# A change to a kernel

A Trainium2 kernel in raw Bass. Each change is traced through the code before it is run; then its result is given, and at the end why.

## The inputs

The reference program's inputs, by name, type and shape:

~~~text
x: float32 [32, 128, 128]
ctx_1024: float32 [32, 128, 128]
L0_xattn_Wq: float32 [128, 128]
L0_xattn_Wk: float32 [128, 128]
L0_xattn_Wv: float32 [128, 128]
L0_xattn_Wo: float32 [128, 128]
L0_ffn_norm_weight: float32 [128]
L0_ffn_router_w: float32 [8, 128]
L0_ffn_sw1: float32 [128, 512]
L0_ffn_sb1: float32 [512]
L0_ffn_sw2: float32 [512, 128]
L0_ffn_sb2: float32 [128]
L0_ffn_ew1: float32 [8, 128, 512]
L0_ffn_eb1: float32 [8, 512]
L0_ffn_ew2: float32 [8, 512, 128]
L0_ffn_eb2: float32 [8, 128]
L1_xattn_w_q: float32 [128, 128]
L1_xattn_w_k: float32 [128, 128]
L1_xattn_w_v: float32 [128, 128]
L1_xattn_w_o: float32 [128, 128]
L1_ffn_Wg: float32 [8, 128]
L1_ffn_ln_scale: float32 [8, 128]
L1_ffn_ln_bias: float32 [8, 128]
L1_ffn_W1: float32 [8, 128, 32]
L1_ffn_b1: float32 [8, 32]
L1_ffn_W2: float32 [8, 32, 128]
L1_ffn_b2: float32 [8, 128]
~~~

## The kernel

This version passes the check below. Parts that the changes do not touch are left out, as marked.

~~~python
from contextlib import ExitStack
import numpy as np
import concourse.bass as bass
from concourse import mybir
P = 128
B = 32
H, D = 16, 8
BLK = 8
GB = 4
G = B // GB
GT = GB * P
E0, HID = 8, 512
NE = E0 + 1
HB = HID // P
E1, H1 = 8, 32
NB1 = E1 * H1 // P
SLOTS = 3
YG = 8
WARM = 10
SCALES_AT = (0, 16, 28, 32)
EARLY_STATS = 22
V_COLS = 2 * (D + 1)
V_HALF = BLK * V_COLS + D + 1
Q_TERMS = (0, 0, 0, 1, 1, 2)
K_TERMS = (0, 1, 2, 0, 1, 0)
TILE = P // 2
SCORE_ROWS = TILE - 2
STACKS = 2 * len(Q_TERMS)
MAX_ROWS = 2 * 2 * BLK
CHUNK = 4
HALF = B // 2
HBLK = (2 * HALF * P + E0 * (P - 1)) // P
HCHUNK = -(-HBLK // CHUNK)
HSLOT = HCHUNK * CHUNK
NBLK, NCHUNK, NSLOT = 2 * HBLK, 2 * HCHUNK, 2 * HSLOT
CHUNKS_IN = 3
CHUNKS_OUT = 2
SCALE = float(1.0 / np.sqrt(np.float32(D)))
EPS_LN, EPS_RMS, EPS_TOP = 1e-5, 1e-8, 1e-6
ALU = mybir.AluOpType
ACT = mybir.ActivationFunctionType
F32 = mybir.dt.float32
BF16 = mybir.dt.bfloat16
F32R = mybir.dt.float32r
U32 = mybir.dt.uint32
AX = mybir.AxisListType.X
def wait(eng, sem, value):
    if not (isinstance(value, int) and value <= 0):
        eng.wait_ge(sem, value)
def slot_of(k):
    return k // HBLK * HSLOT + k % HBLK
def chunk_blocks(c):
    first = c // HCHUNK * HBLK
    return first + CHUNK * (c % HCHUNK), first + min(CHUNK * (c % HCHUNK + 1), HBLK)
class Stage:
    pass
class Kernel:
    def __init__(self, nc, ins, out):
        self.nc, self.ins, self.out = nc, ins, out
        self.ctx = ExitStack()
        self.open_sems = []
    def sb(self, name, shape, dtype=F32):
        return self.ctx.enter_context(self.nc.sbuf_tensor(name, shape, dtype))
    def sem(self, name):
        self.open_sems.append(self.nc.alloc_semaphore(name=name))
        return self.open_sems[-1]
    def renew_semaphores(self):
        self.nc.clear_and_free_semaphores(self.open_sems)
        self.open_sems = []
        self.nc.all_engine_barrier()
    def sems(self, prefix, names):
        return {n: self.sem(f"{prefix}_{n}") for n in names.split()}
    def build(self):
        nc = self.nc
        with self.ctx:
            self.x = self.sb("x", [P, B, P])
            sc = self.sb("scratch", [P, 8 * GT])[:]
            self.c_in = sc[:, 0:2 * GT].rearrange("p (r n) -> p r n", r=2)
            self.cT = sc[:, 2 * GT:4 * GT].rearrange("p (r n) -> p r n", r=2)
            self.xT = sc[:, 4 * GT:6 * GT].rearrange("p (r n) -> p r n", r=2)
            self.xn = sc[:, 6 * GT:7 * GT]
            self.hat = sc[:, 7 * GT:8 * GT]
            self.x_norm = sc.rearrange("p (b t) -> p b t", b=B)
            self.temp = self.sb("temp", [P, 8, GT])
# ... lines 85 to 88 left out
            self.q_stack = self.sb("q_stack", [P, SLOTS, BLK * GT], BF16)
            self.k_stack = self.sb("k_stack", [P, SLOTS, BLK * GT], BF16)
            self.one_rows = self.sb("one_rows", [P, 2], BF16)
            self.nmT = self.sb("nmT", [MAX_ROWS, 2, P], BF16)
# ... lines 93 to 95 left out
            self.xs = nc.dram_tensor("xs", (NSLOT * P, P), F32)
# ... lines 97 to 113 left out
    def consts(self):
# ... lines 115 to 118 left out
        with nc.Block() as block:
            @block.gpsimd
            def _(pool):
# ... lines 122 to 129 left out
                nc.gpsimd.tensor_tensor(pair[:], self.ident[:, SCORE_ROWS:TILE], self.ident[:, TILE + SCORE_ROWS:P],
# ... lines 131 to 162 left out
    def attention(self, l):
        nc, ps = self.nc, self.psum
        rope = l == 0
        s = self.sems(f"a{l}", """w_in stats mv veps rstd xn xn_tr c_tr xT cT mm_q mm_k v_mm
            t1_q t2_q rot_q t1_k t2_k rot_k high_q high_k rest_q rest_k mid_q mid_k low_q low_k v_out
            zeroed p1 negmax nm_zero split_high split nm_tr nm_out
            p2 exps v_zero v_st pv u_out u_tr den y y_tr yT o_mm x_add routed0 routed""")
        x_in = [self.sem(f"a{l}_x_in{g}") for g in range(G)]
        c_in = [self.sem(f"a{l}_c_in{r}") for r in range(2)]
        stacked = [self.sem(f"a{l}_stacked{r}") for r in range(SLOTS)]
        gathered = [self.sem(f"a{l}_gathered{r}") for r in range(YG)]
        nm_sent = [self.sem(f"a{l}_nm_sent{r}") for r in range(2)]
        cleared = [self.sem(f"a{l}_cleared{r}") for r in range(SLOTS)] if l == 0 else None
        C_AT, V_AT, K_AT, Q_AT, X_AT = (-4, -1, -2, 0, -2) if rope else (-4, -1, -2, 4, 2)
        STAT_AT, NORM_AT = (-9, -4) if rope else (-6, -1)
        HIGH_AT = 3 if rope else 1
        MID_AT = 4 if rope else 2
        LATE = 22 if rope else 26
        GATHER = 20
        FIRST = -17
        with ExitStack() as local:
            def sb(name, shape, dtype=F32):
                return local.enter_context(nc.sbuf_tensor(f"a{l}_{name}", shape, dtype))
            v_all = sb("v", [P, B, P])
            parts = [sb(f"{n}_parts", [P, 2, 3, GT], BF16) for n in "qk"]
            q_stack, k_stack, nmT = self.q_stack, self.k_stack, self.nmT
# ... lines 189 to 192 left out
            negmax = sb("negmax", [P, 2, 2, BLK])
# ... lines 194 to 196 left out
            v_par = v_st[:].rearrange("p r (n x) -> p r n x", n=2)[:, :, :, 0:BLK * V_COLS]
            v_heads = v_par.rearrange("p r n (m c) -> p r n m c", c=V_COLS)
            u = sb("u", [P, 2, P])
            rden = sb("rden", [P, BLK, 2])
            y = sb("y", [P, P])
            yT = sb("yT", [P, P])
            yg = sb("yg", [P, YG, 2, P]) if l == 1 else None
            t2 = [sb(f"t2_{n}", [P, GT]) for n in "qk"] if rope else None
            rot = [sb(f"rot_{n}", [P, GT]) for n in "qk"] if rope else None
            rest = [sb(f"rest_{n}", [P, GT]) for n in "qk"]
            if l == 1:
                self.ffn1_buffers(sb)
            w_q, w_qs, w_k, w_ks, w_v, w_o = (self.attn_w[:, n] for n in range(6))
            weights = ((w_q, w_qs), (w_k, w_ks))
            cos4 = self.rope_t[:, 0:1].to_broadcast([P, GB, P])
            sin4 = self.rope_t[:, 1:2].to_broadcast([P, GB, P])
            pt = self.temp[:].rearrange("p (r h a) (b t) -> p r h a b t", r=2, h=2, b=4)
            P1_BANK, P2_BANK, A_BANK, B_BANK, PV_BANK, TAIL_BANK = 0, 2, 4, 5, 6, 7
            nm_psum = ps[:, PV_BANK].bitcast(BF16)[:, 4 * P:5 * P]
            sums = ps[:, TAIL_BANK, 0:2 * P].rearrange("p (m c) -> p m c", c=32)[:, :, 0:V_COLS].rearrange(
                "p m (n d) -> p m n d", n=2)
            y_heads = y[:].rearrange("p (n m d) -> p m n d", n=2, m=BLK)
            zero_word = self.zero[:].to_broadcast([P, BLK * GT // 2])
            one_word = self.one_rows[:].bitcast(F32).to_broadcast([P, BLK * GT // 2])
            qk = "qk"
            def four(ap):
                return ap.rearrange("p (b t) -> p b t", b=GB)
            def at(t, offset, first=0):
                g, j = (t - offset) // GB + 2, (t - offset) % GB
                return g if j == first and 0 <= g < G else None
            def p1_bank(b, unit):
                return A_BANK if b >= LATE and unit == 1 else P1_BANK
            def ring(g):
                return g % SLOTS, g // SLOTS + 1
            with nc.Block() as block:
                @block.sync
                def _(sp):
                    def load_c(g):
                        wait(sp, s["c_tr"], g - 1)
                        sp.dma_start(four(self.c_in[:, g % 2]), self.ins["ctx"][:, bass.ts(g, GB)],
                                     ).then_inc(c_in[g % 2], 16)
                    if l == 0:
                        sp.dma_start(self.x[:, 0:GB], self.ins["x"][:, 0:GB]).then_inc(x_in[0], 16)
                    load_c(0)
                    sp.dma_start(self.attn_w[:], self.ins[f"attn_w{l}"]).then_inc(s["w_in"], 16)
                    if rope:
                        sp.dma_start(self.rope_t[:], self.ins["rope"]).then_inc(s["w_in"], 16)
                    load_c(1)
                    if l == 1:
                        self.ffn1_load(sp)
                    if l == 0:
                        for g in range(1, G):
                            sp.dma_start(self.x[:, bass.ts(g, GB)], self.ins["x"][:, bass.ts(g, GB)],
                                         ).then_inc(x_in[g], 16)
                    def stack(g, w, part):
                        slot = g % SLOTS
                        sp.wait_ge(s[("high_", "mid_", "low_")[part] + qk[w]], g + 1)
                        if part == 0 and w == 1:
                            if l == 0:
                                sp.wait_ge(cleared[slot], 2)
                            wait(sp, s["p2"], 2 * GB * (g - SLOTS + 1))
                        for t in range(len(Q_TERMS)):
                            if (Q_TERMS, K_TERMS)[w][t] != part:
# ... lines 260 to 271 stand in the diff
                def _(pool):
                    nc.gpsimd.memset(nm_cols[:], 0.0).then_inc(s["nm_zero"], 1)
                    nc.gpsimd.memset(v_st[:], 0.0).then_inc(s["v_zero"], 1)
                    pool.wait_ge(s["v_zero"], 1)
                    pool.wait_ge(s["nm_zero"], 1)
                    for r in range(2):
                        nc.gpsimd.memset(v_heads[:, r, :, :, D:D + 1], 1.0).then_inc(s["v_st"], 1)
                    def gather(b):
                        wait(pool, s["routed"], b - HALF - YG + 1)
                        for n in range(2):
                            pool.indirect_dma_start(yg[:, b % YG, n], None, self.ys[:],
                                                    bass.IndirectOffsetOnAxis(self.slots[:, b, n:n + 1], 0),
                                                    ).then_inc(gathered[b % YG], 16)
                    def inverse_std(g):
                        pool.wait_ge(s["mv"], GB * (g + 1))
                        nc.gpsimd.tensor_scalar(veps[:, g % 2], mv[:, g % 2, :, 1], EPS_LN, None, ALU.add).then_inc(s["veps"], 1)
                        pool.wait_ge(s["veps"], g + 1)
                        wait(pool, s["xn"], 2 * (g - 1))
                        nc.gpsimd.tensor_tensor(rstd[:, g % 2], veps[:, g % 2], self.half[:, 0:GB], ALU.pow).then_inc(s["rstd"], 1)
                    def rotate(w, g):
                        n = qk[w]
                        pool.wait_ge(s["t1_" + n], g + 1)
                        pool.wait_ge(s["t2_" + n], g + 1)
                        nc.gpsimd.tensor_tensor(rot[w][:], rot[w][:], t2[w][:], ALU.add).then_inc(s["rot_" + n], 1)
                    def remainder(w, g):
                        n = qk[w]
                        pool.wait_ge(s["high_" + n], g + 1)
                        wait(pool, s["low_" + n], g)
                        nc.gpsimd.tensor_tensor(rest[w][:], rot[w][:], parts[w][:, g % 2, 0], ALU.subtract,
                                                ).then_inc(s["rest_" + n], 1)
                    def low(w, g):
                        n = qk[w]
                        pool.wait_ge(s["mid_" + n], g + 1)
                        nc.gpsimd.tensor_tensor(parts[w][:, g % 2, 2], rest[w][:], parts[w][:, g % 2, 1], ALU.subtract,
                                                ).then_inc(s["low_" + n], 1)
                    def values(b):
                        pool.wait_ge(s["v_out"], b // GB + 1)
                        if b == 0:
                            pool.wait_ge(s["v_st"], 2)
                        wait(pool, s["pv"], 2 * (b - 1))
                        nc.gpsimd.tensor_copy(v_heads[:, b % 2, :, :, 0:D],
                                              v_all[:, b].rearrange("p (n m d) -> p n m d", n=2, d=D),
                                              ).then_inc(s["v_st"], 1)
                    def split(b):
                        r = b % 2
                        pool.wait_ge(s["negmax"], 2 * b + 2)
                        wait(pool, s["nm_tr"], b - 1)
                        nc.gpsimd.tensor_copy(nm_parts[:, r, :, 0], negmax[:, r]).then_inc(s["split_high"], 1)
                        pool.wait_ge(s["split_high"], b + 1)
                        nc.gpsimd.tensor_tensor(nm_parts[:, r, :, 1], negmax[:, r], nm_parts[:, r, :, 0],
                                                ALU.subtract).then_inc(s["split"], 1)
                    if l == 0:
                        nc.gpsimd.memset(q_stack[:, 2].bitcast(F32), 0.0).then_inc(cleared[2], 1)
                    for t in range(FIRST, B + 2):
                        if 0 <= t - 1 < B:
                            split(t - 1)
                        if 0 <= t - 2 < B:
                            values(t - 2)
                        for w, offset in ((1, K_AT), (0, Q_AT)):
                            g = at(t, offset + 2)
                            if rope and g is not None:
                                rotate(w, g)
                            g = at(t, offset + HIGH_AT)
                            if rope and g is not None:
                                remainder(w, g)
                            g = at(t, offset + MID_AT)
                            if g is not None:
                                low(w, g)
                        g = at(t, STAT_AT + 3)
                        if g is not None:
                            inverse_std(g)
                        if l == 1 and HALF <= t + GATHER < B:
                            gather(t + GATHER)
                        if l == 1 and t == 0:
                            self.ffn1_weights_pool(pool)
                    if l == 0:
                        self.inverse_scales(pool, 0)
                        self.inverse_scales(pool, 1)
                    if l == 1:
                        self.ffn1_pool(pool)
                @block.scalar
                def _(act):
                    def copy_c(g):
                        act.wait_ge(s["c_tr"], g + 1)
                        wait(act, s["v_mm"], g - 1)
                        wait(act, s["mm_k"], (2 if rope else 1) * (g - 1))
                        nc.scalar.activation(self.cT[:, g % 2], ps[:, B_BANK], ACT.Copy).then_inc(s["cT"], 1)
                    def copy_x(g):
                        act.wait_ge(s["xn_tr"], g + 1)
                        wait(act, s["mm_q"], (2 if rope else 1) * (g - 1))
                        nc.scalar.activation(self.xT[:, g % 2], ps[:, B_BANK], ACT.Copy).then_inc(s["xT"], 1)
                    def copy_v(g):
                        act.wait_ge(s["v_mm"], g + 1)
                        nc.scalar.activation(v_all[:, bass.ts(g, GB)], four(ps[:, B_BANK]), ACT.Copy).then_inc(s["v_out"], 1)
                    def high(w, g):
                        n = qk[w]
                        act.wait_ge(s[("rot_" if rope else "mm_") + n], g + 1)
                        if g >= 2:
                            slot, turns = ring(g - 2)
                            act.wait_ge(stacked[slot], 16 * STACKS * turns)
                        nc.scalar.activation(parts[w][:, g % 2, 0], rot[w][:] if rope else ps[:, A_BANK],
                                             ACT.Copy).then_inc(s["high_" + n], 1)
                    def middle(w, g):
                        n = qk[w]
                        act.wait_ge(s["rest_" + n], g + 1)
                        nc.scalar.activation(parts[w][:, g % 2, 1], rest[w][:], ACT.Copy).then_inc(s["mid_" + n], 1)
                    def exp(b, half):
                        act.wait_ge(s["p2"], 2 * b + half + 1)
                        wait(act, s["pv"], 2 * (b - 2) + half + 1)
                        nc.scalar.activation(pt[:, b % 2, half].rearrange("p a b t -> p a (b t)"),
                                             ps[:, P2_BANK:P2_BANK + 2], ACT.Exp, scale=SCALE).then_inc(s["exps"], 1)
                    def copy_u(b):
                        act.wait_ge(s["pv"], 2 * b + 2)
                        wait(act, s["u_tr"], b)
                        nc.scalar.activation(u[:].rearrange("p a t -> p (a t)"), ps[:, PV_BANK, 0:2 * P], ACT.Copy,
                                             ).then_inc(s["u_out"], 1)
                    def copy_nm(b):
                        r = b % 2
# ... lines 390 to 403 stand in the diff
                        nc.scalar.activation(yT[:], ps[:, TAIL_BANK, 0:P], ACT.Copy).then_inc(s["yT"], 1)
                    if l == 0:
                        for slot in range(2):
                            nc.scalar.activation(q_stack[:, slot].bitcast(F32), zero_word, ACT.Copy,
                                                 ).then_inc(cleared[slot], 1)
                        nc.scalar.activation(k_stack[:, 1].bitcast(F32), one_word, ACT.Copy).then_inc(cleared[1], 1)
                    for t in range(FIRST, B + 4):
                        if 0 <= t - 3 < B:
                            exp(t - 3, 1)
                        if 0 <= t - 1 < B:
                            copy_nm(t - 1)
                        for w, offset in ((1, K_AT), (0, Q_AT)):
                            g = at(t, offset + HIGH_AT)
                            if g is not None:
                                high(w, g)
                            g = at(t, offset + MID_AT)
                            if g is not None:
                                middle(w, g)
                        for piece, offset in ((copy_c, C_AT), (copy_v, V_AT), (copy_x, X_AT)):
# ... lines 423 to 430 stand in the diff
                            copy_u(t - 3)
                        if 0 <= t - 4 < B:
                            copy_yT(t - 4)
                        n = NSLOT * GB // B
                        if l == 0 and t >= 0 and t % GB == 1 and t < B:
                            rows = self.xs[:].rearrange("(c p) d -> p c d", p=P)
                            act.dma_start(rows[:, bass.ts(t // GB, n)], self.zeros[:].unsqueeze(1).to_broadcast([P, n, P]),
                                          ).then_inc(self.cleared_rows, 16)
                        if l == 1 and t == 4:
                            self.ffn1_weights_act(act)
                    if l == 1:
                        self.ffn1_act(act, B_BANK, A_BANK, P1_BANK, PV_BANK)
                @block.vector
                def _(dve):
                    def routed(b):
                        dve.wait_ge(gathered[b % YG], 32 * ((b - HALF) // YG + 1))
                        nc.vector.scalar_tensor_tensor(self.x[:, b], yg[:, b % YG, 0], self.gates[:, b, 0:1],
                                                       self.x[:, b], ALU.mult, ALU.add).then_inc(s["routed0"], 1)
                    def routed_second(b):
                        dve.wait_ge(s["routed0"], b - HALF + 1)
                        nc.vector.scalar_tensor_tensor(self.x[:, b], yg[:, b % YG, 1], self.gates[:, b, 1:2],
                                                       self.x[:, b], ALU.mult, ALU.add).then_inc(s["routed"], 1)
                    def statistics(g, j):
                        b = GB * g + j
                        if l == 0:
                            dve.wait_ge(x_in[g], 16)
                        elif b >= HALF:
                            routed(b)
                            routed_second(b)
                            dve.wait_ge(s["routed"], b - HALF + 1)
                        nc.vector.bn_stats(bn[:, g % 2, j], self.x[:, b]).then_inc(s["stats"], 1)
                        dve.wait_ge(s["stats"], b + 1)
                        wait(dve, s["rstd"], g - 1)
                        wait(dve, s["xn"], 2 * (g - 1))
                        nc.vector.bn_aggr(mv[:, g % 2, j], bn[:, g % 2, j]).then_inc(s["mv"], 1)
                    def norm(g, half):
                        dve.wait_ge(s["mv"], GB * (g + 1))
                        dve.wait_ge(s["rstd"], g + 1)
                        wait(dve, s["xn_tr"], g)
                        for j in (2 * half, 2 * half + 1):
                            last = nc.vector.tensor_scalar(self.xn[:, j * P:(j + 1) * P], self.x[:, GB * g + j],
                                                           mv[:, g % 2, j, 0:1], rstd[:, g % 2, j:j + 1], ALU.subtract, ALU.mult)
                        last.then_inc(s["xn"], 1)
                    def rotate(w, g):
                        n = qk[w]
                        dve.wait_ge(s["mm_" + n], 2 * g + 1)
                        wait(dve, s["high_" + n], g)
                        wait(dve, s["rest_" + n], g)
                        nc.vector.tensor_tensor(four(rot[w][:]), four(ps[:, A_BANK]), cos4, ALU.mult,
                                                ).then_inc(s["t1_" + n], 1)
                    def rotate_swapped(w, g):
                        n = qk[w]
                        dve.wait_ge(s["mm_" + n], 2 * g + 2)
                        wait(dve, s["rot_" + n], g)
                        nc.vector.tensor_tensor(four(t2[w][:]), four(ps[:, A_BANK]), sin4, ALU.mult,
                                                ).then_inc(s["t2_" + n], 1)
                    def remainder(w, g):
                        n = qk[w]
                        dve.wait_ge(s["high_" + n], g + 1)
                        wait(dve, s["low_" + n], g)
                        nc.vector.tensor_tensor(rest[w][:], ps[:, A_BANK], parts[w][:, g % 2, 0], ALU.subtract,
# ... lines 492 to 504 left out
                    def normalise(b):
# ... lines 506 to 509 left out
                        nc.vector.tensor_tensor(y_heads, sums[:, :, :, 0:D], rden[:].unsqueeze(3).to_broadcast([P, BLK, 2, D]),
                                                ALU.mult).then_inc(s["y"], 1)
                    nc.vector.memset(ps[:, PV_BANK], 0.0).then_inc(s["zeroed"], 1)
                    if l == 0:
                        for slot in (0, 2):
                            nc.vector.tensor_copy(k_stack[:, slot].bitcast(F32), one_word).then_inc(cleared[slot], 1)
# ... lines 516 to 519 left out
                    for t in range(FIRST, B + 4):
# ... lines 521 to 524 left out
                        for j in range(GB):
                            g = at(t, STAT_AT + j)
                            if g is not None:
                                statistics(g, j)
                        for half in range(2):
                            g = at(t, NORM_AT + half)
                            if g is not None:
# ... lines 532 to 534 left out
                        for w, offset in ((1, K_AT), (0, Q_AT)):
                            g = at(t, offset)
                            if rope and g is not None:
                                rotate(w, g)
                            g = at(t, offset + 1)
                            if g is not None:
# ... lines 541 to 560 left out
                def _(pe):
                    def a_free(t):
                        for w, offset in ((1, K_AT), (0, Q_AT)):
                            g = at(t, offset)
                            if g is not None:
                                pe.wait_ge(s[("t1_" if rope else "rest_") + qk[w]], g + 1)
                            g = at(t, offset + 1)
                            if rope and g is not None:
                                pe.wait_ge(s["t2_" + qk[w]], g + 1)
                    def b_free(t):
                        for done, offset in (("cT", C_AT), ("v_out", V_AT), ("xT", X_AT)):
                            g = at(t, offset)
                            if g is not None:
# ... lines 574 to 590 left out
                    def cols(stack, b, blk, par, rows):
                        c0 = blk * GT + b % GB * P
                        return stack[TILE * par:TILE * par + rows, b // GB % SLOTS, c0:c0 + P]
                    def p1(b, unit):
# ... lines 595 to 603 left out
                        for j in range(4):
                            for par in range(2):
                                blk = 4 * unit + j
                                last = nc.tensor.matmul(ps[:, bank + par, bass.ts(j, P)],
                                                        cols(q_stack, b, blk, par, SCORE_ROWS),
                                                        cols(k_stack, b, blk, par, SCORE_ROWS),
                                                        start=True, stop=True, tile_position=(TILE * par, 0))
                        last.then_inc(s["p1"], 1)
                    def p2(b, half):
                        pe.wait_ge(nm_sent[b % 2], 32 * (b // 2 + 1))
                        wait(pe, s["exps"], 2 * b + half)
                        for j in range(4):
                            for par in range(2):
                                blk = 4 * half + j
                                last = nc.tensor.matmul(ps[:, P2_BANK + par, bass.ts(j, P)],
                                                        cols(k_stack, b, blk, par, TILE),
                                                        cols(q_stack, b, blk, par, TILE),
                                                        start=True, stop=True, tile_position=(TILE * par, 0))
                        last.then_inc(s["p2"], 1)
                    def pv(b, half):
                        if half == 0:
                            pe.wait_ge(s["v_st"], b + 3)
                            wait(pe, s["u_out"], b)
                            pe.wait_ge(s["nm_out"], min(b + 3, B))
# ... lines 628 to 635 left out
                    def transpose_nm(b):
                        pe.wait_ge(s["split"], b + 1)
                        wait(pe, s["u_out"], b - 2)
                        wait(pe, s["nm_out"], b)
# ... lines 640 to 655 left out
                    for t in range(FIRST, B + 4):
# ... lines 657 to 664 left out
                        if 0 <= t - 3 < B:
                            p2(t - 3, 1)
                        if 0 <= t < B:
                            if t % GB == 0:
                                slot, turns = ring(t // GB)
                                pe.wait_ge(stacked[slot], 16 * STACKS * turns)
# ... lines 671 to 675 left out
                        for w, offset in ((1, K_AT), (0, Q_AT)):
                            for swapped in range(2 if rope else 1):
                                g = at(t, offset + swapped)
                                if g is not None:
# ... lines 680 to 686 left out
                        if 0 <= t - 2 < B:
                            p2(t - 2, 0)
# ... lines 689 to 693 left out
                        for piece, offset in ((transpose_c, C_AT), (product_v, V_AT), (transpose_x, X_AT)):
                            g = at(t, offset)
                            if g is not None:
                                for back in range(1, GB):
                                    b_free(t - back)
                                piece(g)
                        if 0 <= t - 4 < B:
                            output(t - 4)
                    if l == 1:
                        self.ffn1_pe(pe, s, B_BANK, A_BANK, P1_BANK, P2_BANK, PV_BANK, TAIL_BANK)
    def ffn0(self):
        nc, ps = self.nc, self.psum
        s = self.sems("f0", """small_in b2_src bias_in sel tri iota b_hi b_rest b_mid b_low rows_zero
            b2_in sw_in w_in xn xn_tr xT logit_mm prob
            top eq rank best m0 left m1 mask total rtot prefix scan small pos slot block_of
            up h down acc bx_tr bxT bw bup bh0 bh1 bdown by add0 add1""")
        gathered = [self.sem(f"f0_gathered{g}") for g in range(G // 2)]
        chunk_in = [self.sem(f"f0_chunk_in{r}") for r in range(CHUNKS_IN)]
        stored = [self.sem(f"f0_stored{r}") for r in range(CHUNKS_OUT)]
        UP_BANK, PFX_BANK, XT_BANK = 0, 7, 6
        OUT_BANKS = (4, 5)
        XT_BANKS = (6, 5, 4) + (XT_BANK,) * (G - 3)
        U_BANKS, X_BANKS, Y_BANKS = ((0, 1), (2, 3)), (6, 4), (5, 7)
        LOGIT_COL = 2 * E0 * HALF
        SH = E0
        xn = self.x_norm
        with ExitStack() as local:
            def sb(name, shape, dtype=F32):
                return local.enter_context(nc.sbuf_tensor(f"f0_{name}", shape, dtype))
            rw = sb("rw", [P, E0])
            nw = sb("nw", [P, 1])
            b2_src = sb("b2_src", [1, P])
            b_rest = sb("b_rest", [1, P])
            b_parts = sb("b_parts", [1, 3, P], BF16)
            b2_shared = sb("b2_shared", [P, P], BF16)
            b2_all = sb("b2_all", [P, E0, P])
            sel3 = sb("sel3", [P, P], BF16)
            tri = sb("tri", [P, P], BF16)
            ones16 = sb("ones16", [P, P], BF16)
            mv, scale = self.fmv, self.fscale
            iota_i = sb("iota_i", [P, E0], mybir.dt.int32)
            rev = sb("rev", [P, E0])
            starts_i = sb("starts_i", [1, HSLOT], mybir.dt.int32)
            starts = sb("starts", [1, HSLOT])
            prob = sb("prob", [P, B, E0])
            spare = self.attn_w[:].rearrange("p n d -> p (n d)")
            left = spare[:, 0:E0 * HALF].rearrange("p (b e) -> p b e", e=E0)
            eq = spare[:, E0 * HALF:2 * E0 * HALF].rearrange("p (b e) -> p b e", e=E0)
            m0 = sb("m0", [P, B, E0])
            m1 = sb("m1", [P, B, E0])
            mask = sb("mask", [P, 2, E0, HALF], BF16)
            top = sb("top", [P, 2, B])
            best = sb("best", [P, 2, B])
            total = sb("total", [P, B])
            rtot = sb("rtot", [P, B])
            run = spare[:, 2 * E0 * HALF:3 * E0 * HALF]
            pos = self.temp[:, 3, 0:E0 * HALF]
            small = sb("small", [P, 10, E0])
            slotf = sb("slotf", [P, B, 2])
            after = sb("after", [1, HSLOT, E0 - 1], BF16)
            blockf = sb("blockf", [1, HSLOT])
            block_of = sb("block_of", [1, NSLOT], U32)
            w1 = sb("w1", [P, NE, HID + HB])
            w2 = sb("w2", [P, NE, HID])
            xT = sb("xT", [P, G, GT])
            h = sb("h", [P, 2, HB, GT])
            bxT = sb("bxT", [P, 2, P])
            bw = sb("bw", [P, 2, HID + HB])
            y_out = sb("y_out", [P, CHUNKS_OUT * CHUNK, P])
            chunks = xn[:, 0:CHUNKS_IN * CHUNK]
            xs_rows = self.xs[:].rearrange("(c p) d -> p c d", p=P)
            ys_rows = self.ys[:].rearrange("(c p) d -> p c d", p=P)
            yg = xT[:].rearrange("p (n g) (j d) -> p n (g j) d", n=2, d=P)
            tiles = [slice(HALF * i, HALF * (i + 1)) for i in range(2)]
            with nc.Block() as block:
                @block.sync
                def _(sp):
                    for dst, name in ((rw[:], "f0_rw"), (nw[:], "f0_nw")):
                        sp.dma_start(dst, self.ins[name]).then_inc(s["small_in"], 16)
                    sp.dma_start(b2_src[:], self.ins["f0_b2"][SH:NE]).then_inc(s["b2_src"], 16)
                    sp.dma_start(w1[:, SH, 0:HID], self.ins["f0_w1"][:, SH]).then_inc(s["sw_in"], 16)
                    sp.dma_start(w2[:, SH], self.ins["f0_w2"][:, SH]).then_inc(s["sw_in"], 16)
                    sp.dma_start(w1[:, :, HID:HID + HB], self.ins["f0_b1"].rearrange("p (e h) -> p e h", e=NE),
                                 ).then_inc(s["bias_in"], 16)
                    sp.wait_ge(s["b_low"], 1)
                    sp.wait_ge(s["rows_zero"], 1)
                    for part in range(3):
                        sp.dma_start(b2_shared[part:part + 1], b_parts[:, part]).then_inc(s["b2_in"], 16)
                    for e in range(E0):
                        sp.dma_start(w1[:, e, 0:HID], self.ins["f0_w1"][:, e]).then_inc(s["w_in"], 16)
                        sp.dma_start(w2[:, e], self.ins["f0_w2"][:, e]).then_inc(s["w_in"], 16)
                    sp.dma_start(b2_all[:], self.ins["f0_b2"][0:E0].unsqueeze(0).to_broadcast([P, E0, P]),
                                 ).then_inc(s["w_in"], 16)
                    def load(c):
                        first, end = chunk_blocks(c)
                        r = c % CHUNKS_IN * CHUNK
                        sp.dma_start(chunks[:, r:r + end - first], xs_rows[:, first:end]).then_inc(chunk_in[c % CHUNKS_IN], 16)
                    for c in range(NCHUNK):
                        if c % HCHUNK == 0:
                            sp.wait_ge(self.scattered[c // HCHUNK], 16 * 2 * HALF)
                        if c == 0:
                            for first in range(CHUNKS_IN):
                                load(first)
                        if c + CHUNKS_IN < NCHUNK:
                            if (c + CHUNKS_IN) // HCHUNK == 1:
                                sp.wait_ge(self.scattered[1], 16 * 2 * HALF)
                            sp.wait_ge(s["bx_tr"], chunk_blocks(c)[1])
                            load(c + CHUNKS_IN)
                        first, end = chunk_blocks(c)
                        r = c % CHUNKS_OUT * CHUNK
                        sp.wait_ge(s["by"], end)
                        sp.dma_start(ys_rows[:, first:end], y_out[:, r:r + end - first]).then_inc(stored[c % CHUNKS_OUT], 16)
                    for r in range(CHUNKS_OUT):
                        sp.wait_ge(stored[r], 16 * len(range(r, NCHUNK, CHUNKS_OUT)))
                @block.gpsimd
                def _(pool):
                    def scatter(b):
                        p = b // HALF
                        pool.wait_ge(s["slot"], p + 1)
                        for n in range(2):
                            pool.indirect_dma_start(
                                self.xs[:], bass.IndirectOffsetOnAxis(self.slots[:, b, n:n + 1], 0), xn[:, b], None,
                            ).then_inc(self.scattered[p], 16)
                    self.inverse_scales(pool, 2)
                    nc.gpsimd.memset(b2_shared[:], 0.0).then_inc(s["rows_zero"], 1)
                    nc.gpsimd.memset(tri[:], 1.0).then_inc(s["tri"], 1)
                    nc.gpsimd.memset(ones16[:], 1.0).then_inc(s["tri"], 1)
                    nc.gpsimd.memset(sel3[:], 1.0).then_inc(s["sel"], 1)
                    nc.gpsimd.iota(iota_i[:], pattern=[[1, E0]], base=0, channel_multiplier=0).then_inc(s["iota"], 1)
                    nc.gpsimd.iota(starts_i[:], pattern=[[P, HSLOT]], base=0, channel_multiplier=0,
                                   ).then_inc(s["iota"], 1)
                    pool.wait_ge(s["sel"], 1)
# ... lines 826 to 842 left out
                    for r in range(CHUNKS_OUT):
                        pool.wait_ge(stored[r], 16 * len(range(r, HCHUNK, CHUNKS_OUT)))
# ... lines 845 to 850 left out
                def _(act):
                    def copy_xT(g):
                        act.wait_ge(s["xn_tr"], g + 1)
                        nc.scalar.activation(xT[:, g], ps[:, XT_BANKS[g]], ACT.Copy, scale=nw[:, 0:1]
# ... lines 855 to 887 left out
                    for k in range(NBLK + 1):
                        if k < NBLK:
                            act.wait_ge(s["bx_tr"], k + 1)
                            wait(act, s["bup"], 2 * (k - 1))
                            nc.scalar.activation(bxT[:, k % 2], ps[:, X_BANKS[k % 2], 0:P], ACT.Copy,
# ... lines 893 to 903 left out
                def _(dve):
# ... lines 905 to 962 left out
                    def places(p):
# ... lines 964 to 1007 left out
                        nc.vector.tensor_copy(self.slots[:, tiles[p]], slotf[:, tiles[p]]).then_inc(s["slot"], 1)
# ... lines 1009 to 1051 left out
                    def block_weights(k):
                        slot = slot_of(k)
# ... lines 1054 to 1057 left out
                        e = dve.value_load(block_of[0:1, slot:slot + 1], min_val=0, max_val=E0 - 1)
# ... lines 1059 to 1075 left out
                    for k in range(NBLK + 4):
# ... lines 1077 to 1085 left out
                        if 0 <= k - 2 < NBLK:
                            n = k - 2
                            c = slot_of(n) // CHUNK
                            dve.wait_ge(s["bdown"], n + 1)
                            wait(dve, stored[c % CHUNKS_OUT], 16 * (c // CHUNKS_OUT))
                            nc.vector.tensor_tensor(y_out[:, slot_of(n) % (CHUNK * CHUNKS_OUT)], ps[:, Y_BANKS[n % 2], 0:P],
                                                    b2_all[:, expert.pop(n)], ALU.add).then_inc(s["by"], 1)
                @block.tensor
                def _(pe):
# ... lines 1095 to 1101 left out
                    def logits(g):
                        pe.wait_ge(s["xT"], g + 1)
                        if g == G // 2:
                            pe.wait_ge(s["prob"], 1)
                            pe.wait_ge(s["slot"], 1)
# ... lines 1107 to 1173 left out
                    def block_transpose(k):
                        slot = slot_of(k)
# ... lines 1176 to 1180 left out
                        if slot % CHUNK == 0:
                            c = slot // CHUNK
                            pe.wait_ge(chunk_in[c % CHUNKS_IN], 16 * (c // CHUNKS_IN + 1))
                        wait(pe, s["bxT"], k - 1)
                        nc.tensor.transpose(ps[:, X_BANKS[k % 2], 0:P], chunks[:, slot % (CHUNK * CHUNKS_IN)], self.ident[:],
                                            ).then_inc(s["bx_tr"], 1)
                    def block_up(k):
                        slot = slot_of(k)
                        if k == HBLK:
                            pe.wait_ge(s["block_of"], 6)
                        experts[k] = pe.value_load(block_of[0:1, slot:slot + 1], min_val=0, max_val=E0 - 1)
# ... lines 1192 to 1200 left out
                    def block_down(k):
# ... lines 1202 to 1205 left out
                        if k == 1:
                            pe.wait_ge(s["slot"], 2)
# ... lines 1208 to 1256 left out
    def ffn1_load(self, sp):
# ... lines 1258 to 1260 left out
        for dst, name in pairs:
            sp.dma_start(dst[:], self.ins[name]).then_inc(f.s["w_in"], 16)
    def ffn1_store(self, sp):
        f = self.f1
        for g in range(G):
            sp.wait_ge(f.s["out"], g + 1)
            sp.dma_start(self.out[:, bass.ts(g, GB)], self.x[:, bass.ts(g, GB)]).then_inc(f.out_dma[g % 2], 16)
        for r in range(2):
            sp.wait_ge(f.out_dma[r], 16 * G // 2)
# ... lines 1270 to 1300 left out
    def ffn1_weights_act(self, act):
# ... lines 1302 to 1304 left out
        for part in range(3):
            act.dma_start(f.b2_rows[E1 * (part + 1):E1 * (part + 2)], f.b2_parts[:, part]).then_inc(f.s["b2_rows"], 16)
# ... lines 1307 to 1316 left out
    def ffn1_act(self, act, XT_BANK, GATE_BANK, UP_BANK, DOWN_BANK):
        nc, ps, f = self.nc, self.psum, self.f1
        def copy_xT(g):
            act.wait_ge(f.s["xh_tr"], g + 1)
            wait(act, f.s["up"], NB1 * (g - 1))
            nc.scalar.activation(f.xT[:, g % 2], ps[:, XT_BANK], ACT.Copy).then_inc(f.s["xT"], 1)
        def copy_out(g):
            act.wait_ge(f.s["down"], g + 1)
            wait(act, f.s["back"], g)
            nc.scalar.activation(f.outT[:], ps[:, DOWN_BANK], ACT.Copy).then_inc(f.s["outT"], 1)
        def copy_mask(g):
            act.wait_ge(f.s["mask_tr"], g + 1)
            wait(act, f.s["down"], g)
            nc.scalar.activation(f.maskT[:], ps[0:4 * E1, GATE_BANK].bitcast(BF16)[:, GT:2 * GT], ACT.Copy,
# ... lines 1331 to 1412 left out
    def ffn1_pe(self, pe, a, XT_BANK, GATE_BANK, UP_BANK, SPREAD_BANK, DOWN_BANK, BACK_BANK):
# ... lines 1414 to 1453 left out
        def down(g):
            if g == 0:
                pe.wait_ge(f.s["b2_rows"], 16 * 3)
                pe.wait_ge(a["u_out"], B)
                pe.wait_ge(a["nm_out"], B)
# ... lines 1459 to 1488 left out
def rope_tables():
# ... lines 1490 to 1494 left out
    return np.stack([cos.T[order // 2], sin.T[order // 2] * sign[:, None]], axis=1).astype(np.float32)
def channel_order():
    return np.arange(P).reshape(2, BLK, D).transpose(0, 2, 1).reshape(-1)
def kernel(**inputs):
# ... lines 1499 to 1507 left out
    for l, (q, k, v, o) in enumerate((("L0_xattn_Wq", "L0_xattn_Wk", "L0_xattn_Wv", "L0_xattn_Wo"),
                                      ("L1_xattn_w_q", "L1_xattn_w_k", "L1_xattn_w_v", "L1_xattn_w_o"))):
        arrays[f"attn_w{l}"] = np.ascontiguousarray(np.stack(
# ... lines 1511 to 1537 left out
~~~

## The check

Each version is built for the chip and then run in the instruction-level simulator with its race detector on. The run must end, and the outputs must be finite and agree with the reference within bounds. A version can fail by a data race, a semaphore race, a deadlock, NaN or inf, wrong values, a read of memory that it has not written, or a refusal by the build. The simulator fills memory that was never written with NaN and refuses most reads of bytes that still belong to an earlier tile. The race detector takes semaphore waits and drains, with what follows from them, as order. Queue order serves between TensorE's matmuls and transposes, except in the row-tile case below; on another engine it does not order a compute instruction's write after an earlier compute instruction's read, whatever the distance. It also counts as data races, when nothing orders them, two engines on one PSUM bank and 32-partition quadrant, reads included; two matmuls from different row tiles of one tiling mode into one bank and quadrant; and two Pool instructions in which different Q7 cores both read or both write the same 16 partitions, the cores being counted from each operand's start partition. A wait on an engine's compute instruction covers its earlier compute instructions. Most reads of SBUF or PSUM bytes last written under another tensor's name are refused, padding included.

## Change 1, to the kernel above

~~~diff
--- before.py
+++ after.py
@@ -260,12 +260,28 @@
                                 continue
                             sp.dma_start((q_stack, k_stack)[w][t:P:BLK, slot], parts[w][:, g % 2, part],
                                          ).then_inc(stacked[slot], 16)
-                    for g in range(G):
-                        if g + 2 < G:
+                    def send_nm(b):
+                        r = b % 2
+                        sp.wait_ge(s["nm_out"], b + 1)
+                        wait(sp, s["p2"], 2 * (b - SLOTS * GB) + 2)
+                        for n in range(2):
+                            rows = q_stack[SCORE_ROWS + n:P:TILE, b // GB % SLOTS].rearrange(
+                                "p (b j t) -> p b j t", b=BLK, j=GB)[:, :, b % GB]
+                            sp.dma_start(rows, nmT[2 * BLK * n:2 * BLK * (n + 1), r]).then_inc(nm_sent[r], 16)
+                    for t in range(FIRST, B + 2):
+                        if 0 <= t - 1 < B:
+                            send_nm(t - 1)
+                        g = at(t, C_AT + 1)
+                        if g is not None and g + 2 < G:
                             load_c(g + 2)
-                        for w in (1, 0):
-                            for part in range(3):
-                                stack(g, w, part)
+                        for w, offset in ((1, K_AT), (0, Q_AT)):
+                            g = at(t, offset + HIGH_AT)
+                            if g is not None:
+                                stack(g, w, 0)
+                            g = at(t, offset + MID_AT)
+                            if g is not None:
+                                stack(g, w, 1)
+                                stack(g, w, 2)
                     if l == 1:
                         self.ffn1_store(sp)
                 @block.gpsimd
@@ -390,14 +406,6 @@
                         act.wait_ge(s["nm_tr"], b + 1)
                         wait(act, nm_sent[r], 32 * (b // 2))
                         nc.scalar.activation(nmT[:, r], nm_psum[0:MAX_ROWS], ACT.Copy).then_inc(s["nm_out"], 1)
-                    def send_nm(b):
-                        r = b % 2
-                        act.wait_ge(s["nm_out"], b + 1)
-                        wait(act, s["p2"], 2 * (b - SLOTS * GB) + 2)
-                        for n in range(2):
-                            rows = q_stack[SCORE_ROWS + n:P:TILE, b // GB % SLOTS].rearrange(
-                                "p (b j t) -> p b j t", b=BLK, j=GB)[:, :, b % GB]
-                            act.dma_start(rows, nmT[2 * BLK * n:2 * BLK * (n + 1), r]).then_inc(nm_sent[r], 16)
                     def copy_yT(b):
                         act.wait_ge(s["y_tr"], b + 1)
                         wait(act, s["o_mm"], b)
@@ -423,8 +431,6 @@
                             g = at(t, offset + 1)
                             if g is not None:
                                 piece(g)
-                        if 0 <= t - 1 < B:
-                            send_nm(t - 1)
                         if 0 <= t - 2 < B:
                             exp(t - 2, 0)
                         if 0 <= t - 3 < B:
~~~

### Trace

1. Diff hunks.
- Hunk 1, SP stream of `attention`, both layers: the loop `for g in range(G)` becomes `for t in range(FIRST, B + 2)`. It holds `send_nm(t - 1)`, `load_c(g + 2)` at `C_AT + 1`, `stack(g, w, 0)` at `offset + HIGH_AT`, and `stack(g, w, 1)`, `stack(g, w, 2)` at `offset + MID_AT`. It touches `q_stack`, `k_stack`, `nmT`, `self.c_in`, `nm_sent`, `stacked`, `nm_out`, `p2`, `c_tr` and `high/mid/low`.
- Hunk 2, ACT: the definition of `send_nm` goes, with its waits on `nm_out` and `p2`.
- Hunk 3, ACT: the call `send_nm(t - 1)` between the copies and `exp(t - 2, 0)` goes.

2. Does the moved DMA keep its waits? The SP version has `sp.wait_ge(s["nm_out"], b + 1)`, so the ACT write of `nmT[:, r]` is complete before the DMA reads it. The reuse of `nmT` is held by `wait(act, nm_sent[r], 32 * (b // 2))` in `copy_nm`: for b=2 it asks 32, the two DMAs of b=0. For b=3 it asks 32 on `nm_sent[1]`, the DMAs of b=1. That is unchanged. An SP DMA between two SBUF tensors without cast is legal, and the Trainium skill ("DMA: Bandwidth & Descriptors") puts SP and ACT alike on the hardware descriptor path. Operands close.

3. Do the nm rows collide with the stack rows? `q_stack[SCORE_ROWS + n:P:TILE]` is rows 62, 126 and 63, 127. `stack` writes `[t:P:BLK]` with t below 6, so residues 0 to 5 modulo 8; 62 and 63 have residues 6 and 7. They are disjoint. The old turn's readers are covered by `wait(sp, s["p2"], 2 * (b - SLOTS * GB) + 2)`: b=12 asks 2, both halves of batch 0. No race there.

4. `load_c`: `at(t, C_AT + 1)` with offset -3 gives t = 4g-11. g=0 at t=-11 loads group 2, after `c_tr` reaches 1; g=5 at t=9 loads group 7, after `c_tr` reaches 6. PE transposes group g at offset -4, t = 4g-12, so the count is reached just before, and group g+2 is needed only at t = 4g-4. Each load precedes its use. This piece holds in both layers, as C_AT is -4 in both.

5. The SP stream is one in-order stream, so each blocking wait now delays later `send_nm` calls. What does each `stack` wait for? `if part == 0 and w == 1:` brings `wait(sp, s["p2"], 2 * GB * (g - SLOTS + 1))`, that is 8(g-2), both halves of batches 0 to 4g-9. Those batches need `pe.wait_ge(nm_sent[b % 2], 32 * (b // 2 + 1))`, which only SP now supplies. So `send_nm(4g-9)`, at t = 4g-8, has to come before `stack(g, 1, 0)` in the SP stream. The placement has to be computed per layer.

6. Layer 0 (`rope`): K_AT=-2, HIGH_AT=3, offset 1. From `(t - 1)//4 + 2 = g`, t = 4g-7. For g=3, t=5: the wait is `p2` >= 8, batches 0 to 3. `send_nm(3)` ran at t=4. PE issues `p2(3, 1)` at its t=6, needing exps from `exp(3, 0)` at ACT t=5. ACT at t=5 runs `copy_nm(4)`, which waits for 64 on `nm_sent[0]`, the sends of 0 and 2, already issued. For g=7, t=21: `p2` >= 40, batches to 19; `send_nm(19)` ran at t=20. For g=0 to 2 the value is not positive and `wait` skips it. The other stack points are K mid at 4g-6, Q high at 4g-5 and Q mid at 4g-4, the old order, and `p1` of group g needs them at t=4g. Layer 0 gets through, by one trip.

7. Layer 0's `cleared` waits: `sp.wait_ge(cleared[slot], 2)` stands before the first K stack of each slot. Those clears are issued by ACT, DVE and Pool before their t loops and depend on nothing from SP here. `send_nm(0)` comes at t=1, after the group 0, 1 and 2 K-high waits at t=-7, -3 and 1. At t=1 the send comes just before group 2's K-high, and slot 0 was already waited for. This closes.

8. Layer 1: the tuples give C_AT, V_AT, K_AT, Q_AT, X_AT = -4, -1, -2, 4, 2, HIGH_AT=1, MID_AT=2. K high has offset -1, so t = 4g-9. For g=3: `at(3, -1)`: (3+1)//4 + 2 = 3, j = 0, so it fires at t=3. SP at t=3 first runs `send_nm(2)`; then `at(3, -3)` has j = 6 % 4 = 2, no load; then `stack(3, 1, 0)`. Its wait is `2 * GB * (3 - 3 + 1)` = 8.

9. Can `p2` reach 8? It is incremented once per half, in batch order. Batches 0, 1 and 2 give 6. `p2(3, 0)` executes `pe.wait_ge(nm_sent[1], 32 * (3 // 2 + 1))` = 64. `nm_sent[1]` has 32 from `send_nm(1)`; the other 32 belong to `send_nm(3)`, at SP t=4. SP does not leave t=3 until `p2` is 8. ACT no longer has a `send_nm`, so nobody else raises `nm_sent`. PE stops at 6 and SP waits for 8: a cycle.

10. Is the `p2` value possibly carried over from layer 0? `s = self.sems(f"a{l}", ...)` makes fresh semaphores per layer, and `p2` starts at zero. Could a trip before t=3 already have stopped SP? K highs for g=0, 1 and 2 are at t=-9, -5 and -1 with skipped waits; Q group 0 high and mid are at t=-3 and -2, Q group 1 at t=1 and 2, following ACT's same trips. SP reaches t=3. The old loop had the same wait of 8, but sends stood on ACT, so batch 3's send was not behind it.

11. Remaining places, layer 1. K of group g+1 is now stacked before Q of group g: K high 1 at t=-5, Q high 0 at t=-3. These are different slots, and `stacked[slot]` counts one group per turn, since the next turn's K waits on `p2`. No mixed count. The last send is b=31 at t=32, within `range(FIRST, B + 2)`.

12. Weighing. Operands, row sets, counts and layer 0's order all hold on the printed lines. The one fault is certain on every schedule: in layer 1, SP at t=3 waits for `p2` >= 8 in `stack(3, 1, 0)`, while batch 3's `p2` waits for `nm_sent[1]` >= 64 from `send_nm(3)` behind it. The forecast is a hang, with no race found ahead of it.

Verdict before the run: it deadlocks (chance of passing: 3 in 100).

### Result

The version deadlocked.

~~~text
DeadlockException: Deadlock detected!
simulate(): machine quiescent with 8 timeline(s) still parked — deadlock:
  Core 0: SP waits for PE, PE waits for SP.
  Core 0: SP is stuck at I-13594 (DMACopy, kernel.py:261): a1_p2 (Sem140) is 6 and must be >= 8. PE I-16606 (Matmult, kernel.py:624) would add 1, but comes 8 instructions after I-16598, where PE is stuck; 57 more instructions would add to it.
  Core 0: PE is stuck at I-16598 (EventSemaphore, just before kernel.py:624): a1_nm_sent1 (Sem177) is 32 and must be >= 64. SP I-13598 (DMACopy, kernel.py:270) would add 16, but comes 3 instructions after I-13594, where SP is stuck; 29 more instructions would add to it.
  Core 0: PL is stuck at I-13977 (TensorCopy, kernel.py:328): a1_pv (Sem144) is 4 and must be >= 6. PE I-16618 (Matmult, kernel.py:638) would add 1, but comes 18 instructions after I-16598, where PE is stuck; 59 more instructions would add to it.
  Core 0: DVE is stuck at I-15261 (TensorTensor, kernel.py:509): a1_o_mm (Sem151) is 1 and must be >= 2. PE I-16631 (Matmult, kernel.py:649) would add 1, but comes 28 instructions after I-16598, where PE is stuck; 30 more instructions would add to it.
  Core 0: ACT is stuck at I-14406 (EventSemaphore, just before kernel.py:397): a1_p2 (Sem140) is 6 and must be >= 7. PE I-16606 (Matmult, kernel.py:624) would add 1, but comes 8 instructions after I-16598, where PE is stuck; 57 more instructions would add to it.
~~~

## Trying a fix

Steps 8 and 9 found it: SP at `kernel.py:261` holds `a1_p2` at 6 of 8, PE holds `a1_nm_sent1` at 32 of 64. `stack(g, 1, 0)` must follow `send_nm(4g-9)`; the `MID_AT` trip, 4g-8 in layer 1, gives that order.

~~~diff
--- before.py
+++ after.py
@@ -276,9 +276,7 @@
                             load_c(g + 2)
                         for w, offset in ((1, K_AT), (0, Q_AT)):
-                            g = at(t, offset + HIGH_AT)
+                            g = at(t, offset + MID_AT)
                             if g is not None:
                                 stack(g, w, 0)
-                            g = at(t, offset + MID_AT)
-                            if g is not None:
                                 stack(g, w, 1)
                                 stack(g, w, 2)
~~~

At t=4 SP now sends batch 3 before it waits for `p2` >= 8; at t=20 it sends batch 19 before it waits for 40. PE reaches `p2(4g-9, 1)` at t=4g-6 without a later send. Q of group g is stacked by 4g-2 in layer 1 and 4g-4 in layer 0, before `p1` at 4g. Counts and DMA order within a group stay. Left-out PE and DVE waits are the remaining risk, a small one. Chance of passing: 90 in 100.

The patched version passed the check.

The pass shows that no deadlock, race or wrong value is left in the simulated run. The patched version was not run on a chip. The patch cures the fault: each wait for batches up to 4g-9 now follows their sends, all of which stay on SP. It gives up issuing the high parts at `HIGH_AT`, also for Q and layer 0, where the cycle did not ask for it. The forecast's PE trips rest partly on left-out lines.

## Why change 1 failed

The deciding rule comes from the code and the message: one engine's stream is in order, so a wait in it must not need a count that depends on an instruction issued later in the same stream.

The same `stack` wait stands in the kernel before the change. There the sends were issued by ACT, so a stalled SP did not hold them back.

A chip would hang as well (not run): the two waits need each other on every schedule, and the Trainium skill's page on debugging hangs lists unsatisfiable semaphore waits as a cause of hangs.

The trace in hindsight. The trace's forecast was right. Step 9 decided it, with step 8 placing the wait at t=3. Step 7 has false words: `send_nm(0)` comes "after the group 0, 1 and 2 K-high waits". At t=1 the send stands before group 2's K high, so only groups 0 and 1 precede it, as the step's next sentence says. Its closure is unaffected.

The semaphores in the message all begin with `a1_`, so the run got past layer 0, as step 6 argued by one trip. The failing run did not settle the race closures of steps 2, 3 and 11 for the later part of layer 1, which it never reached. The patched version ran through that part with no race reported, though with the high parts stacked a trip later.

To carry over. When DMA issues move onto another engine's in-order stream, compute for each layer's offsets the trip of every blocking wait in it, those already there and those moved in, and check that no wait needs a count that depends on an instruction issued later in that stream.
